# A change to a kernel

A Trainium2 kernel in raw Bass. Each change is traced through the code before it is run; then its result is given, and at the end why.

## The inputs

The reference program's inputs, by name, type and shape:

~~~text
x: float32 [128, 64, 128]
ctx_1024: float32 [128, 64, 128]
mask_BxSxS2_bf0: bool [128, 64, 64]
L0_attn_Wq: float32 [128, 128]
L0_attn_bq: float32 [128]
L0_attn_Wk: float32 [128, 128]
L0_attn_bk: float32 [128]
L0_attn_Wv: float32 [128, 128]
L0_attn_bv: float32 [128]
L0_attn_Wo: float32 [128, 128]
L0_attn_bo: float32 [128]
L0_xattn_Wq: float32 [128, 128]
L0_xattn_Wk: float32 [128, 128]
L0_xattn_Wv: float32 [128, 128]
L0_xattn_Wo: float32 [128, 128]
L0_ffn_W1: float32 [8, 512, 128]
L0_ffn_W2: float32 [8, 128, 512]
L0_ffn_Wr: float32 [8, 128]
~~~

## The kernel

This version passes the check below. Parts that the changes do not touch are left out, as marked.

~~~python
import numpy as np
import concourse.bass as bass
from concourse import mybir
from contextlib import ExitStack
F32, F16, BF16, U8, U32, I32 = (mybir.dt.float32, mybir.dt.float16, mybir.dt.bfloat16, mybir.dt.uint8, mybir.dt.uint32, mybir.dt.int32)
ACT = mybir.ActivationFunctionType
ALU = mybir.AluOpType
AX = mybir.AxisListType
B, S, D = 128, 64, 128
TOK = B * S
P = 128
NT = TOK // P
GT = 4
GTOK = GT * P
G = NT // GT
GB = GTOK // S
HB = GB // 2
E, DFF, FC = 8, 512, 4
# ... lines 19 to 21 left out
IWS = 1.0 / WS
BIG = float(2.0 ** 100)
PAIRS = [(a, b) for a in range(E) for b in range(a + 1, E)]
# ... lines 25 to 31 stand in the diff
RW = ROW // 2
SEG = 16
NX = 24 + P + 3 * NP + 2 + NJ
class Layer:
    def __init__(self, name, heads, cross, w):
        self.name, self.cross = name, cross
        self.dk = D // heads
        self.quads = heads // 4
        self.nh = self.quads * 2
# ... lines 41 to 47 left out
SELF = Layer("self", 8, False, (0, 1, 2, 3))
CROSS = Layer("cross", 16, True, (4, 5, 6, 7))
def wait(eng, sem, value):
    if isinstance(value, int) and value <= 0:
        return
    eng.wait_ge(sem, value)
def wait_apart(eng, sem, value, reached, count):
    value = value if isinstance(value, int) else eng.to_reg(value)
    eng.wait_ge(reached, count)
    wait(eng, sem, value)
# ... lines 58 to 61 left out
def program(nc, x, ctx_in, mask, wstack, biases, w12, wr, const, out):
    ctx = ExitStack()
    with ctx:
        def sb(name, shape, dt):
            return ctx.enter_context(nc.sbuf_tensor(name, shape, dt))
        def sem(name):
            return ctx.enter_context(nc.semaphore(name))
        X = sb("X", [P, NT, D], F32)
        ident = sb("ident", [P, P], F32)
        cst = sb("cst", [P, NX], F32)
        Wf = sb("Wf", [P, 8, D], F32)
# ... lines 73 to 77 left out
        bfull = sb("bfull", [P, 4 * D], F32)
# ... lines 79 to 83 left out
        ones2 = sb("ones2", [P, GTOK], F16)
# ... lines 85 to 103 left out
        for la in (SELF, CROSS):
            vz[la.name] = [sb(f"vz_{la.name}{i}", [P, 2, GT * la.quads, 2, 2, la.dk + 1], F32) for i in range(2)]
        pr2 = sb("pr2", [P, 1024], F32)
# ... lines 107 to 113 stand in the diff
        xs2 = sb("xs2", [P, 2 * GT, D], F32)
        xs = [xs2[:, i * GT:(i + 1) * GT, :] for i in range(2)]
        z = sb("z", [P, GT, D], F32)
        st = sb("st", [P, GT, 6], F32)
# ... lines 118 to 125 left out
        token = rows_out[:, :, D + 2:RW]
        tri = sb("tri", [P, P], F16)
        ident16 = sb("ident16", [P, P], F16)
# ... lines 129 to 141 stand in the diff
        pos = sb("pos", [P, NT], U32)
        place = sb("place", [P, NJ + 1], BF16)
        lot = sb("lot", [P, 2], BF16)
# ... lines 145 to 162 left out
        sh = [qkh, xth2]
        sl = [qkl, xtl2]
        xt = [q[:].rearrange("p (c r) -> p c r", c=2) for q in cth + ctl]
# ... lines 166 to 179 stand in the diff
            sem(n) for n in "pool_ready prep wh_done w_scaled w_high w_low w_split".split())
        var_eps = sem("var_eps")
        ld_c = [sem("ld_c0"), sem("ld_c1")]
        ld_m = [sem("ld_m0"), sem("ld_m1")]
# ... lines 184 to 191 stand in the diff
        ld_t = [sem(f"ld_t{n}") for n in range(4)]
        ld_r = [sem(f"ld_r{n}") for n in range(2)]
        ld_i = [sem(f"ld_i{n}") for n in range(2)]
        put = [[sem(f"put{i}{n}") for n in range(4)] for i in range(2)]
# ... lines 196 to 211 left out
                body(g, g % 2, min(2, G - 1 - g), g // 2)
        def tiles_of(h):
            return bass.ds(h * GT, GT)
# ... lines 215 to 221 stand in the diff
            return vz[la.name][i][S * jp:S * jp + S, b2_, :, jp, :, 0:la.dk]
        @block.sync
        def _(sp):
            sp.dma_start(ident[:], const[:, 0:P]).then_inc(ld_w, 16)
            sp.dma_start(cst[:], const[:, P:P + NX]).then_inc(ld_w, 16)
            sp.dma_start(Wf[:], wstack.rearrange("w p d -> p w d")).then_inc(ld_w, 16)
            sp.dma_start(Wrf[:], wr).then_inc(ld_w, 16)
            sp.dma_start(bfull[0:1, :], biases).then_inc(ld_w, 16)
            sp.dma_start(bfull[1:2, :], biases).then_inc(ld_w, 16)
            for g in range(2):
                sp.dma_start(X[:, g * GT:(g + 1) * GT, :], x_v[g]).then_inc(ld_x[g], 16)
            with sp.Fori(1, G // 2) as j:
                for i in range(2):
                    wait_apart(sp, ld_x[i], 16 * j, ld_x[i], 16)
                    sp.dma_start(X[:, bass.ds((2 * j + i) * GT, GT), :], x_v[bass.ds(2 * j + i, 1)].rearrange("o p t d -> p (o t) d")).then_inc(ld_x[i], 16)
# ... lines 237 to 239 left out
            sp.dma_start(xd.rearrange("(p r) c -> p r c", p=P), blank[:].unsqueeze(1).to_broadcast([P, NTILE, RW])).then_inc(cleared, 16)
            for g in range(2):
                sp.dma_start(cin[g][:], c_v[g]).then_inc(ld_c[g], 16)
                for c in range(2):
                    sp.dma_start(mraw[g][S * c:S * c + S], m_v[g]).then_inc(ld_m[g], 16)
# ... lines 245 to 248 left out
            sc = sems["cross"]
            with sp.Fori(1, G // 2) as j:
                for i in range(2):
# ... lines 252 to 254 left out
                    for c in range(2):
                        sp.dma_start(mraw[i][S * c:S * c + S], m_v[bass.ds(2 * j + i, 1)].rearrange("o q b k -> q (o b) k")).then_inc(ld_m[i], 16)
# ... lines 257 to 291 left out
        def _(pool):
# ... lines 293 to 300 left out
            for la in (SELF, CROSS):
                for v in vz[la.name]:
                    for jp in range(2):
                        for par in range(2):
                            nc.gpsimd.memset(v[S * jp:S * jp + S, par, :, jp, :, la.dk:la.dk + 1], WS).then_inc(pool_ready, 1)
            def stage(g, i, done, transposed):
                if not isinstance(g, int) or g >= 2:
                    wait_apart(pool, transposed, g - 1, pool_ready, POOL_READY)
                nc.gpsimd.tensor_copy(xs[i][:], X[:, bass.ds(g * GT, GT), :]).then_inc(done, 1)
            def inv_std(g, stats_done, before, done):
                wait_apart(pool, stats_done, g + 1, pool_ready, POOL_READY)
                nc.gpsimd.tensor_scalar(ve[:], mv[:, :, 1], EPS, None, ALU.add).then_inc(var_eps, 1)
                pool.wait_ge(var_eps, before + g + 1)
                nc.gpsimd.tensor_tensor(rstd[:], ve[:], mhalf[:], ALU.pow).then_inc(done, 1)
            def convert(g, i):
                wait_apart(pool, ld_m[i], 16 * (g - i) + 32, pool_ready, POOL_READY)
                if not isinstance(g, int) or g >= 2:
                    wait_apart(pool, sems["cross"]["s"], (g - 1) * CROSS.nh, pool_ready, POOL_READY)
                nc.gpsimd.tensor_copy(mbf[i][:], mraw[i][:]).then_inc(mask_done, 1)
            def split(g, i):
                high, low = (whl.rearrange("p (c h d) -> p c h d", h=2, d=P)[:, :, n, :] for n in range(2))
                src = piece[i].rearrange("p (c d) -> p c d", d=P)
                wait_apart(pool, ld_piece[i], 8 * (g - i) + 16, pool_ready, POOL_READY)
                nc.gpsimd.tensor_scalar(src, src, WS, None, ALU.mult).then_inc(w_scaled, 1)
                wait_apart(pool, w_scaled, g + 1, pool_ready, POOL_READY)
                nc.gpsimd.tensor_copy(high, src).then_inc(w_high, 1)
                wait_apart(pool, w_high, g + 1, pool_ready, POOL_READY)
                nc.gpsimd.tensor_tensor(low, src, high, ALU.subtract).then_inc(w_low, 1)
                wait_apart(pool, w_low, g + 1, pool_ready, POOL_READY)
                nc.gpsimd.tensor_copy(W12[:, bass.ds(g * 2 * PIECE, 2 * PIECE)], whl).then_inc(w_split, 1)
            def low_rows(h):
                wait_apart(pool, r_hr, h + 1, pool_ready, POOL_READY)
                nc.gpsimd.tensor_tensor(xhl[:, tiles_of(h), D:2 * D], X[:, tiles_of(h), :], xhl[:, tiles_of(h), 0:D], ALU.subtract).then_inc(r_lr, 1)
            def running(p):
                wait_apart(pool, r_m, p + 1, pool_ready, POOL_READY)
                for t in range(PT):
                    tile = M16[:, tiles_of_pair(p), :][:, t, :]
                    if t:
                        wait_apart(pool, r_s, PT * p + t, pool_ready, POOL_READY)
                        nc.gpsimd.tensor_tensor(S16[:, t, :], S16[:, t - 1, :], tile, ALU.add).then_inc(r_s, 1)
                    elif first_group(p):
                        nc.gpsimd.tensor_copy(S16[:, 0, :], tile).then_inc(r_s, 1)
                    else:
                        wait_apart(pool, r_rank, p, pool_ready, POOL_READY)
                        nc.gpsimd.tensor_tensor(S16[:, 0, :], S16[:, PT - 1, :], tile, ALU.add).then_inc(r_s, 1)
            def send(tiles):
                for t in tiles:
                    if t % SEG == 0 and t >= 2 * SEG:
                        pool.wait_ge(sent[t // SEG - 2], 16 * SEG)
                    nc.gpsimd.indirect_dma_start(out=xd, out_offset=bass.IndirectOffsetOnAxis(ap=pos[:, t:t + 1], axis=0),
                                                 in_=rows_out[:, t, :], in_offset=None).then_inc(sent[t // SEG], 16)
            def attention(la, before, next_opening):
                s = sems[la.name]
                def ahead(g, i):
# ... lines 355 to 371 stand in the diff
                        ahead(g + 2, i)
                    if late:
                        send(SENT_BEFORE[g])
                    if not la.cross and follow == 0:
# ... lines 376 to 383 stand in the diff
                    if late:
                        send(SENT_AFTER[g])
                    if route and i == 1:
                        running(p - 1)
                    if not la.cross:
# ... lines 389 to 394 stand in the diff
            next_opening, next_groups = attention(CROSS, G, None)
            opening, groups = attention(SELF, 0, next_opening)
            opening()
            groups()
# ... lines 399 to 409 stand in the diff
            def give(j, i, more):
                inv_std(j, f_mv, 2 * G, f_rs)
                wait_apart(pool, f_rs, j + 1, pool_ready, POOL_READY)
                nc.gpsimd.tensor_tensor(nmr[:], mneg[:], rstd[:], ALU.mult).then_inc(f_nm, 1)
# ... lines 414 to 434 left out
        def _(pe):
# ... lines 436 to 440 left out
            def attention(la):
                s = sems[la.name]
                us = units(la)
                W = 4 * (la.dk + 1)
                def XT(g, i):
                    pe.wait_ge(s["xs"], g + 1)
                    wait(pe, s["vh"], g)
                    if la.cross:
                        wait(pe, r_xl, g - 3)
# ... lines 450 to 452 left out
                def CT(g, i):
                    pe.wait_ge(ld_c[i], 8 * (g - i) + 16)
                    wait(pe, s["klo"], g)
                    wait(pe, s["zz"], g - 2)
# ... lines 457 to 467 left out
                def Kp(g, i):
# ... lines 469 to 471 left out
                    else:
                        wait(pe, s["zz"], g - 2)
                        proj(M1[:], la.wk, (xth[i][:], xtl[i][:]), 1, s["k"])
                def Vp(g, i):
                    pe.wait_ge(s["ql"], g + 1)
                    src = (cth[i], ctl[i]) if la.cross else (xth[i], xtl[i])
# ... lines 478 to 483 left out
                def scores(g, u, i):
                    n = g * la.nh + u
                    quad, half = us[u]
                    qc, kc = la.classes(quad)
                    wait(pe, s["ex"], n - 1)
# ... lines 489 to 504 left out
                def less_max(g, u):
                    pe.wait_ge(s["mx"], g * la.nh + u + 1)
                    nc.tensor.matmul(SC[u % 2][:].rearrange("p (r k) -> p r k", k=S), negI[:],
                                     mx[u % 2][:].unsqueeze(2).to_broadcast([P, 8, S]),
                                     start=False, stop=True, skip_group_check=True).then_inc(s["inj"], 1)
                def flip(g, u, i):
                    n = g * la.nh + u
                    pe.wait_ge(s["ex"], n + 1)
                    wait(pe, s["ph"], n - 1)
                    for b in range(HB):
                        m = nc.tensor.transpose(TB[u % 2][:, b * P:(b + 1) * P], pr[u % 2][:, b * P:(b + 1) * P], ident[:])
                    m.then_inc(s["t"], 1)
                def values(g, u, i, early=None):
# ... lines 518 to 524 stand in the diff
                        pe.wait_ge(s["vh"], g + 1)
                    for b in range(HB):
# ... lines 527 to 536 stand in the diff
                    m.then_inc(s["at"], 1)
                def O(g, i):
                    pe.wait_ge(s["al"], g + 1)
                    for t in range(GT):
                        c = slice(t * P, (t + 1) * P)
                        m = three(M1[:, c], (ath[:, c], atl[:, c]), (Wh[:, la.wo, :], Wl[:, la.wo, :]), stop=la.cross)
                        if not la.cross:
                            m = nc.tensor.matmul(M1[:, c], ones2[:, 0:P], b2[:, 3 * D:4 * D], start=False, stop=True)
                    m.then_inc(s["o"], 1)
                def RT(h, vh):
                    pe.wait_ge(s["fin"], h + 1)
                    pe.wait_ge(s["vh"], vh)
                    wait(pe, r_xl, h)
# ... lines 550 to 552 left out
                    else:
                        pe.wait_ge(r_lr, h + 1)
                        for t in range(GT):
                            for n in range(2):
                                half = xhl[:, bass.ds(h * GT + t, 1), n * D:(n + 1) * D].rearrange("p o d -> p (o d)")
                                m = nc.tensor.matmul(M0[:, t * P:(t + 1) * P], half, ident16[:], start=n == 0, stop=n == 1)
                    m.then_inc(r_xt, 1)
                def logits(h, dst):
                    pe.wait_ge(r_xl, h + 1)
                    for t in range(GT):
# ... lines 563 to 575 stand in the diff
                    route = la.cross and not (isinstance(g, int) and g < 2)
                    ranked = la.cross and i == 0 and not (isinstance(g, int) and g < 4)
# ... lines 578 to 586 stand in the diff
                            values(g - 1, la.nh - 1, 1 - i)
                        if u + 1 < la.nh:
                            less_max(g, u + 1)
                        elif follow:
# ... lines 591 to 631 left out
                def last_values():
                    values(G - 1, la.nh - 1, 1)
                def last_out():
# ... lines 635 to 648 stand in the diff
            opening(None, None)
            groups()
            opening, groups, closing = attention(CROSS)
            opening(*last)
            groups()
            closing()
            pe.wait_ge(r_lot, 1)
            nc.tensor.matmul(bank[0][0:1, 0:NJ], lot[:, 0:1], place[:, 0:NJ], start=True, stop=True).then_inc(r_word, 1)
# ... lines 657 to 697 left out
            def turn(j, half, word, last):
                base = offsets(word, 0)
                for k in range(4):
                    i, q, follow = 4 * j + k, 4 * half + k, not (last and k == 3)
                    if k == 3 and follow:
                        word = carried()
                    if follow:
                        ahead = offsets(word, (k + 1) % 4)
# ... lines 706 to 717 left out
            first = offsets(word, 0)
# ... lines 719 to 727 left out
        def _(act):
            act.wait_ge(ld_w, 96)
            nc.scalar.activation(Wh[:], Wf[:], ACT.Copy, scale=WS).then_inc(wh_done, 1)
            def attention(la):
# ... lines 732 to 744 left out
                def classes(g, i, part):
                    act.wait_ge(s["qh"], g + 1)
                    act.wait_ge(s["kh"], g + 1)
                    for c in part:
                        src, dst, c = (qh, qzh[i], c) if c < 4 else (kh, kz[la.name][0][i], c - 4)
# ... lines 750 to 760 left out
                def ex(g, u):
                    act.wait_ge(s["inj"], g * la.nh + u + 1)
                    nc.scalar.activation(pr[u % 2][:], SC[u % 2][:], ACT.Exp).then_inc(s["ex"], 1)
                def ph(g, u):
                    act.wait_ge(s["t"], g * la.nh + u + 1)
                    nc.scalar.activation(pt[u % 2][:], TB[u % 2][:], ACT.Copy).then_inc(s["ph"], 1)
                def ah(g):
                    act.wait_ge(s["at"], g + 1)
                    nc.scalar.activation(ath[:], M1[:], ACT.Copy).then_inc(s["ah"], 1)
                def high_rows(h):
                    act.wait_ge(s["fin"], h + 1)
                    nc.scalar.activation(xhl[:, tiles_of(h), 0:D], X[:, tiles_of(h), :], ACT.Copy).then_inc(r_hr, 1)
                def rh(h):
                    act.wait_ge(r_xt, h + 1)
# ... lines 775 to 786 stand in the diff
                            ex(g, u + 1)
                        elif follow:
                            ex(g + 1, 0)
                        if follow:
# ... lines 791 to 826 left out
                def last_out():
                    ah(G - 1)
# ... lines 829 to 837 left out
            opening, groups, last_out = attention(SELF)
# ... lines 839 to 873 left out
        def _(dve):
            links = [0]
            def link(ins):
                links[0] += 1
                ins.then_inc(prep, 1)
                dve.wait_ge(prep, links[0])
# ... lines 880 to 895 left out
            def attention(la):
                s = sems[la.name]
                us = units(la)
                W = 4 * (la.dk + 1)
                def low(dst, psum, high, scale, done):
                    nc.vector.scalar_tensor_tensor(out=dst, in0=psum, scalar=scale, in1=high, op0=ALU.mult, op1=ALU.subtract).then_inc(done, 1)
                def xl(g, i):
                    dve.wait_ge(s["xh"], g + 1)
                    nc.vector.tensor_tensor(xtl[i][:], M0[:], xth[i][:], ALU.subtract).then_inc(s["xl"], 1)
                def cl(g, i):
                    dve.wait_ge(s["ch"], g + 1)
                    nc.vector.tensor_tensor(ctl[i][:], M1[:], cth[i][:], ALU.subtract).then_inc(s["cl"], 1)
# ... lines 908 to 912 left out
                def classes(g, i, part):
                    dve.wait_ge(s["ql"], g + 1)
                    dve.wait_ge(s["klo"], g + 1)
                    for c in part:
                        src, dst, c = (ql, qzl[i], c) if c < 4 else (kl, kz[la.name][1][i], c - 4)
# ... lines 918 to 922 left out
                def top(g, u):
                    n = g * la.nh + u
# ... lines 925 to 943 stand in the diff
                    dve.wait_ge(s["ah"], g + 1)
                    nc.vector.tensor_tensor(atl[:], M1[:], ath[:], ALU.subtract).then_inc(s["al"], 1)
                def xg(g):
                    return X[:, bass.ds(g * GT, GT), :]
                def stats(g):
                    dve.wait_ge(s["o"], g + 1)
                    nc.vector.scalar_tensor_tensor(out=z[:], in0=M1[:].rearrange("p (t d) -> p t d", t=GT), scalar=IWS, in1=xg(g),
                                                   op0=ALU.mult, op1=ALU.add).then_inc(s["zz"], 1)
# ... lines 952 to 955 left out
                def rl(h):
                    dve.wait_ge(r_xh, h + 1)
                    nc.vector.tensor_tensor(rtl, M0[:], rth, ALU.subtract).then_inc(r_xl, 1)
                def body(g, i, follow, p):
# ... lines 960 to 981 stand in the diff
                            top(g + 1, u + 2 - la.nh)
                        if follow:
                            if u == slot(la, "QK"):
                                qkl(g + 1, 1 - i)
                        if u == slot(la, "AT") and not first:
# ... lines 987 to 999 stand in the diff
                        if follow >= 2:
                            if u == slot(la, "XT"):
                                xl(g + 2, i)
                            if la.cross and u == slot(la, "CT"):
# ... lines 1004 to 1010 stand in the diff
                def opening(last):
                    of_q, *of_k = la.class_slots.values()
# ... lines 1013 to 1029 left out
                    top(0, 1)
                    if la.cross:
                        last["finish"]()
# ... lines 1033 to 1044 stand in the diff
                    keep(G - 1, 1, NPAIR - 1, last_lg[1])
                    select(NPAIR - 1)
# ... lines 1047 to 1053 stand in the diff
                    place_rows(1, 1)
                    words()
                return opening, lambda: over_groups(la, dve, body), closing if la.cross else last
# ... lines 1057 to 1064 left out
            def layer_norm(rs_sem, g, dst, done):
                dve.wait_ge(rs_sem, g + 1)
                for t in range(GT):
                    m = nc.vector.tensor_scalar(dst[:, t, :], z[:, t, :], mv[:, t, 0:1], rstd[:, t:t + 1], ALU.subtract, ALU.mult)
                m.then_inc(done, 1)
            low_index = cst[:, 16:24].unsqueeze(1).to_broadcast([P, PT, E])
# ... lines 1071 to 1079 stand in the diff
                steps_done = [0]
                def then(ins, last=False):
                    steps_done[0] += 1
                    if last:
                        ins.then_inc(r_m, 1)
                    else:
                        ins.then_inc(r_pick, 1)
                        dve.wait_ge(r_pick, PICKS * p + steps_done[0])
                dve.wait_ge(r_keep, 2 * p + 2)
# ... lines 1089 to 1106 left out
            def running_on(p):
                dve.wait_ge(r_m, p + 1)
                dve.wait_ge(r_rank, p)
                for t in range(PT):
                    if t:
                        dve.wait_ge(r_s, PT * p + t)
                    nc.vector.tensor_tensor(S16[:, t, :], S16[:, (t - 1) % PT, :], M16[:, PT * p + t, :], ALU.add).then_inc(r_s, 1)
            def keep(h, i, p, src):
                dve.wait_ge(r_lg, h + 1)
                wait(dve, r_m, p)
                nc.vector.tensor_copy(LG[:, i * GT:(i + 1) * GT, :], by_expert(src)).then_inc(r_keep, 1)
            def of_class(p, src):
# ... lines 1119 to 1125 stand in the diff
                nc.vector.tensor_reduce(ranks[:, tiles_of_pair(p)], product, AX.X, ALU.add).then_inc(r_r, 1)
            def gates_of(c):
                dve.wait_ge(r_ex, c + 1)
                ts = chunk(c)
# ... lines 1130 to 1136 left out
                link(nc.vector.tensor_tensor(gates[:, ts, 0], g0, d, ALU.add))
                link(nc.vector.tensor_tensor(gates[:, ts, 1], g1, d, ALU.subtract))
            def capacity(c):
# ... lines 1140 to 1153 stand in the diff
                ts = slice(chunk(c).start + part * n, chunk(c).start + (part + 1) * n)
                def wide(v):
                    return v.unsqueeze(1).to_broadcast([P, n, NP])
# ... lines 1157 to 1159 left out
                else:
                    link(nc.vector.tensor_tensor(f, ranks[:, ts].unsqueeze(2).to_broadcast([P, n, NP]), wide(room), ALU.is_ge))
                    link(nc.vector.tensor_tensor(f, f, wide(more), ALU.mult))
                    link(nc.vector.tensor_tensor(f, f, wide(start), ALU.add))
                    link(nc.vector.tensor_tensor(f, f, M16[:, ts, :], ALU.mult))
# ... lines 1165 to 1173 stand in the diff
            nc.vector.memset(ones_c, 1.0).then_inc(r_r, 1)
            opening, groups, last = attention(SELF)
            opening(None)
# ... lines 1177 to 1181 left out
            def low(i, q):
                dve.wait_ge(f_s, i + 1)
                nc.vector.tensor_tensor(sl[q % 2][:], s32[q % 2], sh[q % 2][:], ALU.subtract).then_inc(f_sl, 1)
            def mix(i, q, e):
# ... lines 1186 to 1189 left out
                z4, add = zr[q // 4][:, q % 4, :], (zr if e else xa)[q // 4][:, q % 4, :]
                nc.vector.scalar_tensor_tensor(out=z4, in0=bank[4 + q % 4][:, e * P:(e + 1) * P], scalar=row_gate[q // 4][:, q % 4, e:e + 1],
                                               in1=add, op0=ALU.mult, op1=ALU.add).then_inc(f_z if e else f_a, 1)
# ... lines 1193 to 1195 left out
            def moments(j):
# ... lines 1197 to 1203 left out
                nc.vector.tensor_scalar(mneg[:], mv[:, :, 0], -1.0, None, ALU.mult).then_inc(f_mv, 1)
# ... lines 1205 to 1229 left out
            mix(NTILE - 1, 3, 1)
            spread(NTILE - 1, 3)
            moments(NJ - 1)
# ... lines 1233 to 1242 stand in the diff
           L0_attn_bo, L0_xattn_Wq, L0_xattn_Wk, L0_xattn_Wv, L0_xattn_Wo, L0_ffn_W1, L0_ffn_W2, L0_ffn_Wr):
    import concourse.bacc as bacc
    from concourse.bass_utils import run_bass_kernel_spmd
# ... lines 1246 to 1252 left out
    const = np.zeros((P, P + NX), np.float32)
    const[:, 0:P] = np.eye(P)
    for la in (SELF, CROSS):
        head = np.arange(P) // la.dk
        quad, pair, second = head // 4, head % 4 // 2, head % 2
# ... lines 1258 to 1260 left out
    const[:, P + 16:P + 24] = np.arange(E) - E
    const[:, P + 24:2 * P + 24] = np.triu(np.ones((P, P)), 1) - 1
    o = 2 * P + 24
# ... lines 1264 to 1271 stand in the diff
    arrays = {
        "x": np.asarray(x), "ctx_in": np.asarray(ctx_1024), "mask": np.asarray(mask_BxSxS2_bf0),
        "wstack": wstack, "biases": biases,
# ... lines 1275 to 1280 left out
    for name, a in arrays.items():
        feeds[f"{name}_dram"] = np.ascontiguousarray(a)
        args.append(nc.dram_tensor(f"{name}_dram", a.shape, mybir.dt.from_np(a.dtype), kind="ExternalInput").ap())
    args.append(nc.dram_tensor("out_dram", (B, S, D), F32, kind="ExternalOutput").ap())
    program(nc, *args)
    return run_bass_kernel_spmd(nc, [feeds], core_ids=[0]).results[0]["out_dram"]
~~~

## The check

Each version is built for the chip and then run in the instruction-level simulator with its race detector on. The run must end, and the outputs must be finite and agree with the reference within bounds. A version can fail by a data race, a semaphore race, a deadlock, NaN or inf, wrong values, a read of memory that it has not written, or a refusal by the build. The simulator fills memory that was never written with NaN and refuses most reads of bytes that still belong to an earlier tile.

## Change 1, to the kernel above

~~~diff
--- before.py
+++ after.py
@@ -25,7 +25,7 @@
 NP = len(PAIRS)
 NTILE = 4 * ((TOK // P + NP - 1 + 3) // 4)
 NJ = NTILE // 4
-GA = 10
+CHUNKS = (0, 10, 16)
 PT = 2 * GT
 NPAIR = G // 2
 ROW = 2 * D + 8
@@ -107,7 +107,7 @@
         pr = [pr2[:, i * 512:(i + 1) * 512] for i in range(2)]
         pt = [sb(f"pt{i}", [P, 512], F32) for i in range(2)]
         mx = [sb(f"mx{i}", [P, 8], BF16) for i in range(2)]
-        rc = [sb(f"rc{i}", [P, HB, 4], F32) for i in range(2)]
+        rc = [sb(f"rc{i}", [P, GB, 4], F32) for i in range(2)]
         at = [sb(f"at{i}", [P, GT, D], F32) for i in range(2)]
         ath = sb("ath", [P, GTOK], F16)
         atl = sb("atl", [P, GTOK], F16)
@@ -129,13 +129,13 @@
         vz_flat = [v[:].rearrange("p a n b c e -> p (a n b c e)") for v in vz["self"]]
         M16 = vz_flat[0].bitcast(F16)[:, 0:NP * NT].rearrange("p (t c) -> p t c", c=NP)
         rth, rtl = (vz_flat[1].bitcast(F16)[:, n * GTOK:(n + 1) * GTOK] for n in range(2))
-        found = vz_flat[1][:, GTOK:GTOK + 2 * GA * NP].rearrange("p (t c) -> p t c", c=NP)
+        found = vz_flat[1][:, GTOK:GTOK + 20 * NP].rearrange("p (t c) -> p t c", c=NP)
         S16 = blow[:].bitcast(F16)[:, 0:PT * NP].rearrange("p (t c) -> p t c", c=NP)
         product = blow[:, PT * NP // 2:PT * NP // 2 + PT * NP].rearrange("p (t c) -> p t c", c=NP)
         left, same = (bfull[:, n * PT * E:(n + 1) * PT * E].rearrange("p (t e) -> p t e", e=E) for n in range(2))
-        best, first, next_best, second, lesser, both, key = (bfull[:, 380 + PT * n:380 + PT * (n + 1)] for n in range(7))
-        LG = bfull[:, 440:440 + PT * E].rearrange("p (t e) -> p t e", e=E)
-        tab = bfull[:, 2 * PT * E:2 * PT * E + 9 * NP].rearrange("p (n c) -> p n c", c=NP)
+        best, first, next_best, second, lesser, both, key = (bfull[:, 440 + PT * n:440 + PT * (n + 1)] for n in range(7))
+        LG = Wf[:].rearrange("p w d -> p (w d)")[:, 10 * NT:10 * NT + PT * E].rearrange("p (t e) -> p t e", e=E)
+        tab = bfull[:, 2 * PT * E:2 * PT * E + 11 * NP].rearrange("p (n c) -> p n c", c=NP)
         gap, turned, ranks, odds, share, gate0, gate1, shift, base = (
             Wf[:].rearrange("p w d -> p (w d)")[:, n * NT:(n + 1) * NT] for n in range(9))
         blocks = Wf[:].rearrange("p w d -> p (w d)")[:, 9 * NT:9 * NT + NP].bitcast(I32)
@@ -166,14 +166,14 @@
         psum = ctx.enter_context(nc.psum_tensor("psum", [P, 8 * 512], F32))
         bank = [psum[:, i * 512:(i + 1) * 512] for i in range(8)]
         SC, TB, PVB, M0, M1 = bank[0:2], bank[2:4], bank[4:6], bank[6], bank[7]
-        lead = PVB[1][:, 144:]
+        lead = [PVB[1][:, 288:], PVB[0][:, 288:]]
         last_lg, last_rk = SC, TB
         def by_expert(v):
             return v[:, 0:GT * E].rearrange("p (t e) -> p t e", e=E)
         def by_class(v):
             return v[:, 0:PT * NP].rearrange("p (t c) -> p t c", c=NP)
         def totals(v):
-            return v[:, PT * NP:PT * NP + NP]
+            return v[:, 0:NP]
         ld_x = [sem("ld_x0"), sem("ld_x1")]
         ld_w, ld_piece = sem("ld_w"), [sem("ld_piece0"), sem("ld_piece1")]
         pool_ready, prep, wh_done, w_scaled, w_high, w_low, w_split = (
@@ -184,8 +184,8 @@
         mask_done = sem("mask_done")
         NAMES = ("xs xt xh xl ct ch cl q qh ql k kh klo kl kz v vh s mx inj ex t ph pv rc nm at ah al o zz st mv rs fin").split()
         sems = {la.name: {n: sem(f"{la.name}_{n}") for n in NAMES} for la in (SELF, CROSS)}
-        r_xt, r_xh, r_xl, r_lg, r_hr, r_lr, r_pick, r_m, r_s, r_rank, r_r, r_prod, r_keep, r_ex, r_pos, r_lot, r_word, r_tab, r_id, cleared = (sem(n) for n in (
-            "r_xt r_xh r_xl r_lg r_hr r_lr r_pick r_m r_s r_rank r_r r_prod r_keep r_ex r_pos r_lot r_word r_tab r_id cleared".split()))
+        r_xt, r_xh, r_xl, r_lg, r_hr, r_lr, r_pick, r_m, r_s, r_rank, r_r, r_prod, r_keep, r_ex, r_pos, r_lot, r_word, r_tab, r_id, r_count, cleared = (sem(n) for n in (
+            "r_xt r_xh r_xl r_lg r_hr r_lr r_pick r_m r_s r_rank r_r r_prod r_keep r_ex r_pos r_lot r_word r_tab r_id r_count cleared".split()))
         sent = [sem(f"sent{n}") for n in range(NT // SEG)]
         f_h, f_si, f_s, f_sl, f_y, f_xs, f_a, f_z, f_st, f_ag, f_mv, f_rs, f_nm, f_fin = (sem(n) for n in (
             "f_h f_si f_s f_sl f_y f_xs f_a f_z f_st f_ag f_mv f_rs f_nm f_fin".split()))
@@ -215,7 +215,8 @@
         def tiles_of_pair(p):
             return bass.ds(p * PT, PT)
         def chunk(c):
-            return slice(0, GA * GT) if c == 0 else slice(GA * GT, NT)
+            return slice(CHUNKS[c] * GT, CHUNKS[c + 1] * GT)
+        first_tables = CHUNKS[1] + 2
         def vsrc(la, b2_, jp):
             return M0[S * b2_:S * b2_ + S, :].rearrange("p (n j c d) -> p n j c d", j=2, c=2, d=la.dk)[:, :, jp]
         def vdst(la, i, b2_, jp):
@@ -355,17 +356,17 @@
                     if not la.cross:
                         wait_apart(pool, ld_x[i], 8 * (g - i) + 16, pool_ready, POOL_READY)
                     stage(g, i, s["xs"], s["xt"])
-                    if la.cross:
-                        convert(g, i)
                 def opening():
                     if la.cross:
                         pool.wait_ge(sems["self"]["xt"], G)
                         pool.wait_ge(sems["self"]["fin"], 2)
-                    ahead(0, 0)
-                    ahead(1, 1)
+                    for g in range(2):
+                        ahead(g, g)
+                        if la.cross:
+                            convert(g, g)
                 def body(g, i, follow, p):
                     route = la.cross and not (isinstance(g, int) and g < 2)
-                    late = la.cross and isinstance(g, int) and g >= GA + 2
+                    late = la.cross and isinstance(g, int) and g >= first_tables
                     if route:
                         low_rows(g - 2)
                     if follow >= 2:
@@ -376,8 +377,10 @@
                         next_opening()
                     if not first_group(g):
                         inv_std(g - 1, s["mv"], before, s["rs"])
-                    if late and g == GA + 2:
-                        pool.wait_ge(r_lr, GA)
+                    if la.cross and follow >= 2:
+                        convert(g + 2, i)
+                    if late and g == first_tables:
+                        pool.wait_ge(r_lr, CHUNKS[1])
                         pool.wait_ge(r_id, 1)
                         pool.wait_ge(cleared, 16)
                         pool.wait_ge(r_pos, 2)
@@ -389,6 +392,8 @@
                         split(g, i)
                 def groups():
                     over_groups(la, pool, body)
+                    if la.cross:
+                        low_rows(G - 2)
                     inv_std(G - 1, s["mv"], before, s["rs"])
                 return opening, groups
             pool.wait_ge(pool_ready, POOL_READY)
@@ -399,11 +404,10 @@
             pool.wait_ge(sems["self"]["fin"], G)
             nc.gpsimd.iota(token, pattern=[[P, NT], [0, 2]], base=0, channel_multiplier=1).then_inc(r_id, 1)
             next_groups()
-            for h in range(G - 2, G):
-                low_rows(h)
+            low_rows(G - 1)
             pool.wait_ge(r_lr, G)
             pool.wait_ge(r_pos, 4)
-            send(range(GA * GT, NT))
+            send(range(chunk(1).start, chunk(1).stop))
             def take(j, i):
                 wait_apart(pool, ld_r[i], 8 * (j - i) + 16, pool_ready, POOL_READY)
                 nc.gpsimd.tensor_tensor(xa[i], row16[i][:, :, 0:D], row16[i][:, :, D:2 * D], ALU.add).then_inc(f_xs, 1)
@@ -518,7 +522,13 @@
                     n = g * la.nh + u
                     quad, half = us[u]
                     pe.wait_ge(s["ph"], n + 1)
-                    wait(pe, s["nm"], n - 1)
+                    if not la.cross:
+                        wait(pe, s["nm"], n - 1)
+                        dst = PVB[u % 2]
+                    else:
+                        if u % 2 == 0:
+                            wait(pe, s["nm"], g * (la.nh // 2) + u // 2 - 1)
+                        dst = PVB[u // 2 % 2][:, u % 2 * HB * W:]
                     if early:
                         early()
                     if u == 0:
@@ -527,10 +537,10 @@
                         bb = half * HB + b
                         c = slice(b * P, (b + 1) * P)
                         v = vz[la.name][i][:, bb % 2, (bb // 2) * la.quads + quad].rearrange("p j c d -> p (j c d)")
-                        m = nc.tensor.matmul(PVB[u % 2][:, b * W:(b + 1) * W], pt[u % 2][:, c], v, start=True, stop=True)
+                        m = nc.tensor.matmul(dst[:, b * W:(b + 1) * W], pt[u % 2][:, c], v, start=True, stop=True)
                     m.then_inc(s["pv"], 1)
                 def AT(g, i):
-                    pe.wait_ge(s["nm"], (g + 1) * la.nh)
+                    pe.wait_ge(s["nm"], (g + 1) * (la.nh // 2 if la.cross else la.nh))
                     pe.wait_ge(s["klo"], min(g + 3, G) if isinstance(g, int) else g + 3)
                     for t in range(GT):
                         m = nc.tensor.transpose(M1[:, t * P:(t + 1) * P], at[i][:, t, :], ident[:])
@@ -563,13 +573,13 @@
                         rows = [q[:, t * P:(t + 1) * P] for q in (rth, rtl)]
                         m = three(by_expert(dst)[:, t, :], rows, (Wrh[:], Wrl[:]), skip_group_check=True)
                     m.then_inc(r_lg, 1)
-                def rank(p, dst, total=False):
+                def count(dst):
+                    nc.tensor.matmul(totals(dst), ones2[:, 0:P], S16[:, PT - 1, :], start=True, stop=True, skip_group_check=True).then_inc(r_count, 1)
+                def rank(p, dst):
                     pe.wait_ge(r_s, PT * (p + 1))
                     flat = dst[:, 0:PT * NP]
                     nc.tensor.matmul(flat, tri[:], M16[:, tiles_of_pair(p), :].rearrange("p t c -> p (t c)"), start=True, stop=False, skip_group_check=True)
                     m = nc.tensor.matmul(flat, ones2[:, 0:P], S16.rearrange("p t c -> p (t c)"), start=False, stop=True, skip_group_check=True)
-                    if total:
-                        m = nc.tensor.matmul(totals(dst), ones2[:, 0:P], S16[:, PT - 1, :], start=True, stop=True, skip_group_check=True)
                     m.then_inc(r_rank, 1)
                 def body(g, i, follow, p):
                     first = first_group(g)
@@ -578,9 +588,13 @@
                     for u in range(la.nh):
                         flip(g, u, i)
                         if ranked and u == slot(la, "RANK"):
-                            values(g, u - 1, i, lambda: rank(p - 2, lead, isinstance(g, int) and g == GA + 2))
+                            values(g, u - 1, i, lambda: rank(p - 2, lead[0]))
                         elif route and u == slot(la, "LG"):
-                            values(g, u - 1, i, lambda: logits(g - 2, lead))
+                            def narrow():
+                                if isinstance(g, int) and g == first_tables:
+                                    count(lead[1][:, GT * E:])
+                                logits(g - 2, lead[1])
+                            values(g, u - 1, i, narrow)
                         elif u > 0:
                             values(g, u - 1, i)
                         elif not first:
@@ -635,14 +649,17 @@
                     AT(G - 1, 1)
                     O(G - 1, 1)
                 def closing():
+                    last_values()
                     RT(G - 2, G)
-                    last_values()
+                    AT(G - 1, 1)
                     rank(NPAIR - 2, last_rk[0])
                     logits(G - 2, last_lg[0])
-                    last_out()
+                    O(G - 1, 1)
                     RT(G - 1, G)
                     logits(G - 1, last_lg[1])
-                    rank(NPAIR - 1, last_rk[1], True)
+                    pe.wait_ge(r_s, PT * NPAIR)
+                    count(last_rk[1][:, PT * NP:])
+                    rank(NPAIR - 1, last_rk[1])
                 return opening, lambda: over_groups(la, pe, body), closing if la.cross else (last_values, last_out)
             pe.wait_ge(prep, PREP)
             opening, groups, last = attention(SELF)
@@ -775,12 +792,12 @@
                     wait(act, r_lg, h)
                     nc.scalar.activation(rth, M0[:], ACT.Copy).then_inc(r_xh, 1)
                 def odds_of(c):
-                    act.wait_ge(r_m, GA // 2 if c == 0 else NPAIR)
+                    act.wait_ge(r_m, CHUNKS[c + 1] // 2)
                     nc.scalar.activation(odds[:, chunk(c)], gap[:, chunk(c)], ACT.Exp, scale=IWS).then_inc(r_ex, 1)
                 def body(g, i, follow, p):
                     route = la.cross and not (isinstance(g, int) and g < 2)
                     for u in range(la.nh):
-                        if la.cross and u == 0 and isinstance(g, int) and g == GA + 2:
+                        if la.cross and u == 0 and isinstance(g, int) and g == first_tables:
                             odds_of(0)
                         ph(g, u)
                         if u + 1 < la.nh:
@@ -925,19 +942,22 @@
                     dve.wait_ge(s["s"], n + 1)
                     nc.vector.tensor_reduce(mx[u % 2][:], SC[u % 2][:].rearrange("p (r k) -> p r k", k=S), AX.X, ALU.max).then_inc(s["mx"], 1)
                 def norm(g, u, i):
-                    n = g * la.nh + u
                     quad, half = us[u]
-                    dve.wait_ge(s["pv"], n + 1)
-                    pv = PVB[u % 2][:, 0:HB * W].rearrange("p (b jc e) -> p b jc e", b=HB, jc=4)
-                    nc.vector.reciprocal(rc[u % 2][:], pv[:, :, :, la.dk]).then_inc(s["rc"], 1)
+                    many = 2 * HB if la.cross else HB
+                    dve.wait_ge(s["pv"], g * la.nh + u + 1)
+                    n = g * (la.nh // 2) + u // 2 if la.cross else g * la.nh + u
+                    k = (u // 2 if la.cross else u) % 2
+                    raw = PVB[k][:, 0:many * W]
+                    recip = rc[k][:, 0:many]
+                    nc.vector.reciprocal(recip, raw.rearrange("p (b jc e) -> p b jc e", b=many, jc=4)[:, :, :, la.dk]).then_inc(s["rc"], 1)
                     dve.wait_ge(s["rc"], n + 1)
+                    ts = slice(0, GT) if la.cross else slice(half * 2, half * 2 + 2)
                     for c in range(2):
                         for b2_ in range(2):
                             rows = slice(S * c, S * c + S)
-                            src = PVB[u % 2][rows, 0:HB * W].rearrange("p (t b j c e) -> p t b j c e", t=HB // 2, b=2, j=2, c=2)[:, :, b2_, :, c, 0:la.dk]
-                            r = rc[u % 2][rows].rearrange("p (t b) (j c) -> p t b j c", b=2, c=2)[:, :, b2_, :, c].unsqueeze(3).to_broadcast([S, HB // 2, 2, la.dk])
-                            dst = at[i][S * b2_:S * b2_ + S, half * 2:half * 2 + 2, :].rearrange(
-                                "p t (c n j e) -> p t c n j e", c=2, n=la.quads, j=2)[:, :, c, quad]
+                            src = raw[rows].rearrange("p (t b j c e) -> p t b j c e", t=many // 2, b=2, j=2, c=2)[:, :, b2_, :, c, 0:la.dk]
+                            r = recip[rows].rearrange("p (t b) (j c) -> p t b j c", b=2, c=2)[:, :, b2_, :, c].unsqueeze(3).to_broadcast([S, many // 2, 2, la.dk])
+                            dst = at[i][S * b2_:S * b2_ + S, ts, :].rearrange("p t (c n j e) -> p t c n j e", c=2, n=la.quads, j=2)[:, :, c, quad]
                             m = nc.vector.tensor_tensor(dst, src, r, ALU.mult)
                     m.then_inc(s["nm"], 1)
                 def al(g):
@@ -960,22 +980,23 @@
                     first = first_group(g)
                     route = la.cross and not (isinstance(g, int) and g < 2)
                     ranked = la.cross and i == 0 and not (isinstance(g, int) and g < 4)
-                    tables = la.cross and isinstance(g, int) and g == GA + 2
+                    tables = la.cross and isinstance(g, int) and g == first_tables
                     for u in range(la.nh):
                         if u == slot(la, "O") + 1 and not first:
                             stats(g - 1)
-                        if ranked and u == slot(la, "RANK"):
+                        if ranked and u == slot(la, "RANK") + 1:
                             dve.wait_ge(s["pv"], g * la.nh + u)
-                            of_class(p - 2, lead)
+                            of_class(p - 2, lead[0])
+                        if route and u == slot(la, "LG") + 1:
+                            dve.wait_ge(s["pv"], g * la.nh + u)
                             if tables:
-                                whole(lead)
-                        if route and u == slot(la, "LG"):
-                            dve.wait_ge(s["pv"], g * la.nh + u)
-                            keep(g - 2, i, p - 1, lead)
-                        if u > 0:
-                            norm(g, u - 1, i)
-                        elif not first:
-                            norm(g - 1, la.nh - 1, 1 - i)
+                                whole(0, lead[1][:, GT * E:])
+                            keep(g - 2, i, p - 1, lead[1])
+                        if not la.cross or u % 2 == 0:
+                            if u > 0:
+                                norm(g, u - 1, i)
+                            elif not first:
+                                norm(g - 1, la.nh - 1, 1 - i)
                         if u + 2 < la.nh:
                             top(g, u + 2)
                         elif follow:
@@ -987,13 +1008,12 @@
                             al(g - 1)
                         if tables and u == 1:
                             gates_of(0)
-                        if ranked and u == slot(la, "OWN"):
+                        if ranked and u == slot(la, "RANK") + 1:
                             own_rank(p - 2)
-                            if tables:
-                                capacity(0)
-                        if tables and u == slot(la, "OWN") + 1:
+                        if tables and u == slot(la, "LG") + 1:
+                            capacity(0)
                             place_rows(0, 0)
-                        if tables and u == slot(la, "OWN") + 2:
+                        if tables and u == slot(la, "LG") + 2:
                             place_rows(0, 1)
                         if route and u == slot(la, "RT"):
                             rl(g - 2)
@@ -1004,7 +1024,7 @@
                                 cl(g + 2, i)
                         if follow and u in la.class_slots:
                             classes(g + 1, 1 - i, la.class_slots[u])
-                        if u == slot(la, "O") + 1 and not first:
+                        if u == slot(la, "FIN") and not first:
                             finish(g - 1)
                     if route and i == 1:
                         select(p - 1)
@@ -1033,12 +1053,12 @@
                 last = {"norm": lambda: norm(G - 1, la.nh - 1, 1), "al": lambda: al(G - 1),
                         "stats": lambda: stats(G - 1), "finish": lambda: finish(G - 1)}
                 def closing():
+                    last["norm"]()
                     rl(G - 2)
-                    last["norm"]()
                     last["al"]()
-                    last["stats"]()
                     of_class(NPAIR - 2, last_rk[0])
                     own_rank(NPAIR - 2)
+                    last["stats"]()
                     keep(G - 2, 0, NPAIR - 1, last_lg[0])
                     last["finish"]()
                     rl(G - 1)
@@ -1047,7 +1067,7 @@
                     running_on(NPAIR - 1)
                     gates_of(1)
                     of_class(NPAIR - 1, last_rk[1])
-                    whole(last_rk[1])
+                    whole(1, last_rk[1][:, PT * NP:])
                     own_rank(NPAIR - 1)
                     capacity(1)
                     place_rows(1, 0)
@@ -1071,9 +1091,10 @@
             o = 24 + P
             code, steps = cst[:, o:o + NP], cst[:, o + NP:o + 3 * NP]
             lane_rows = cst[:, o + 3 * NP:o + 3 * NP + 1]
-            room, start, ends, more, shifted, ones_c, past, past_b = (tab[:, n] for n in (0, 1, 2, 4, 5, 6, 7, 8))
-            ends_both = tab[:, 2:4].rearrange("p n c -> p (n c)")
-            past_both = tab[:, 7:9].rearrange("p n c -> p (n c)")
+            room, start, more, shifted, ones_c = (tab[:, n] for n in (0, 1, 5, 6, 7))
+            ends = [tab[:, 2 + c] for c in range(2)]
+            past = tab[:, 8]
+            ends_all, past_all = (tab[:, n:n + 2].rearrange("p n c -> p (n c)") for n in (2, 8))
             def each(v):
                 return v.unsqueeze(2).to_broadcast([P, PT, E])
             def select(p):
@@ -1119,7 +1140,8 @@
                 dve.wait_ge(r_rank, p + 1)
                 dve.wait_ge(r_r, p + 1)
                 nc.vector.tensor_tensor(product, M16[:, tiles_of_pair(p), :], by_class(src), ALU.mult).then_inc(r_prod, 1)
-            def whole(src):
+            def whole(c, src):
+                dve.wait_ge(r_count, c + 1)
                 link(nc.vector.tensor_scalar(blocks, totals(src), float(P - 1), None, ALU.add))
             def own_rank(p):
                 dve.wait_ge(r_prod, p + 1)
@@ -1140,14 +1162,14 @@
                 link(nc.vector.tensor_scalar(blocks, blocks, 7, None, ALU.arith_shift_right))
                 if c == 0:
                     link(nc.vector.tensor_scalar(room, blocks, float(P), None, ALU.mult))
-                    link(nc.vector.tensor_tensor_scan(tab[:, 2], ones_c, room, 0.0, ALU.mult, ALU.add))
-                    link(nc.vector.tensor_tensor(start, tab[:, 2], room, ALU.subtract))
+                    link(nc.vector.tensor_tensor_scan(ends[0], ones_c, room, 0.0, ALU.mult, ALU.add))
+                    link(nc.vector.tensor_tensor(start, ends[0], room, ALU.subtract))
                 else:
                     link(nc.vector.tensor_scalar(shifted, blocks, float(P), None, ALU.mult))
                     link(nc.vector.tensor_tensor(more, shifted, room, ALU.subtract))
                     link(nc.vector.tensor_tensor_scan(past, ones_c, more, 0.0, ALU.mult, ALU.add))
-                    link(nc.vector.tensor_scalar(tab[:, 3], past, tab[:, 2, NP - 1:NP], None, ALU.add))
-                    link(nc.vector.tensor_tensor(more, tab[:, 3], shifted, ALU.subtract))
+                    link(nc.vector.tensor_scalar(ends[c], past, ends[c - 1][:, NP - 1:NP], None, ALU.add))
+                    link(nc.vector.tensor_tensor(more, ends[c], shifted, ALU.subtract))
                     link(nc.vector.tensor_tensor(more, more, start, ALU.subtract))
             def place_rows(c, part):
                 n = (chunk(c).stop - chunk(c).start) // 2
@@ -1165,9 +1187,9 @@
                 link(nc.vector.tensor_reduce(base[:, ts], f, AX.X, ALU.add))
                 nc.vector.tensor_tensor(pos[:, ts], base[:, ts], ranks[:, ts], ALU.add).then_inc(r_pos, 1)
             def words():
-                link(nc.vector.tensor_scalar(past_both, ends_both, lane_rows, None, ALU.is_le))
-                link(nc.vector.tensor_tensor(past_both, past_both, steps, ALU.mult))
-                link(nc.vector.tensor_reduce(best[:, 0:1], past_both, AX.X, ALU.add))
+                link(nc.vector.tensor_scalar(past_all, ends_all, lane_rows, None, ALU.is_le))
+                link(nc.vector.tensor_tensor(past_all, past_all, steps, ALU.mult))
+                link(nc.vector.tensor_reduce(best[:, 0:1], past_all, AX.X, ALU.add))
                 nc.vector.tensor_scalar(lot[:, 0:1], best[:, 0:1], 1.0, None, ALU.add).then_inc(r_lot, 1)
                 dve.wait_ge(r_word, 1)
                 nc.vector.tensor_copy(tabw[0:1, :], bank[0][0:1, 0:NJ]).then_inc(r_tab, 1)
@@ -1233,10 +1255,10 @@
 POOL_READY = 5 + 4 * 4 + 4
 PREP = 12
 PICKS = 15
-SENT_BEFORE = {12: range(0), 13: range(4, 12), 14: range(15, 24), 15: range(28, 37)}
-SENT_AFTER = {12: range(0, 4), 13: range(12, 15), 14: range(24, 28), 15: range(37, 40)}
-SLOTS = {"self": {"QK": 0, "V": 1, "AT": 1, "O": 2, "XT": 3},
-         "cross": {"QK": 0, "V": 2, "AT": 3, "O": 4, "XT": 5, "CT": 6, "HIGH": 1, "RANK": 2, "OWN": 3, "RT": 4, "LG": 6}}
+SENT_BEFORE = {12: range(0), 13: range(4, 10), 14: range(15, 22), 15: range(28, 35)}
+SENT_AFTER = {12: range(0, 4), 13: range(10, 15), 14: range(22, 28), 15: range(35, 40)}
+SLOTS = {"self": {"QK": 0, "V": 1, "AT": 1, "O": 2, "XT": 3, "FIN": 3},
+         "cross": {"QK": 0, "V": 2, "AT": 3, "O": 4, "XT": 5, "CT": 6, "FIN": 7, "HIGH": 1, "RT": 3, "RANK": 3, "LG": 5}}
 def slot(la, what):
     return SLOTS[la.name][what]
 def kernel(x, ctx_1024, mask_BxSxS2_bf0, L0_attn_Wq, L0_attn_bq, L0_attn_Wk, L0_attn_bk, L0_attn_Wv, L0_attn_bv, L0_attn_Wo,
@@ -1264,8 +1286,8 @@
     first, second = (np.array([pair[n] for pair in PAIRS]) for n in range(2))
     rows = E * first + second
     const[:, o:o + NP] = rows - 9 * E
-    const[:, o + NP:o + 2 * NP] = np.append(np.diff(rows), rows[0] - rows[-1])
-    const[:, o + 2 * NP:o + 3 * NP] = np.append(np.diff(rows), 0)
+    steps = [np.append(np.diff(rows), last) for last in [rows[0] - rows[-1]] * 1 + [0]]
+    const[:, o + NP:o + 3 * NP] = np.concatenate(steps)
     const[:, o + 3 * NP] = np.arange(P) * P
     lanes = np.arange(NTILE)
     const[lanes, P + NX - NJ + lanes // 4] = float(E) ** (2 * (lanes % 4))
~~~

### Trace

1. Inventory, in diff order.
 - `CHUNKS = (0, 10, 16)` replaces `GA`.
 - `rc` grows to `[P, GB, 4]`. `found` takes `20 * NP`.
 - `best..key` move to bfull 440. `LG` moves to Wf. `tab` gets 11 rows.
 - `lead` becomes `[PVB[1][:, 288:], PVB[0][:, 288:]]`. `totals` starts at 0.
 - Semaphore `r_count` is new. `chunk` now reads `CHUNKS`, and `first_tables` is new.
 - Pool: `convert` moves out of `ahead`; `low_rows(G - 2)` moves before the last `inv_std`.
 - PE: cross `values` fill one PVB bank per two units; `AT` waits for half as many `nm`; `count` leaves `rank`; `closing` is reordered.
 - ACT: constants only.
 - DVE: paired `norm`, moved `of_class`/`keep`/`whole`/`own_rank`/`capacity`/`place_rows`/`finish`, new `closing` order.
 - `past` is renumbered, `ends` becomes a list, the SENT ranges and SLOTS change, and `steps` is rebuilt.

2. Sizes. NP = 28, PT = 8, NT = 64, GT = 4, HB = 4, GB = 8. Cross has 16 heads: dk = 8, quads 4, nh 8, W = 36. A pair of units takes 2·4·36 = 288 columns. `by_class` takes 224, and 288 + 224 = 512, exactly one bank. `lead[1][:, 32:]` with `totals` covers columns 320 to 348. In bfull, `left` and `same` end at 128, `tab` covers 128 to 436, and `best..key` 440 to 496 of 512. In Wf, `blocks` covers 576 to 604 and `LG` 640 to 704 of 1024. `found` covers 512 to 1072 of 2·8·2·2·17 = 1088 floats, above rth/rtl, which end at 512. Within one buffer, none of these ranges overlaps another.

3. Can PE overwrite a PVB bank that `norm` still reads? Let m = 4g + u//2 be the pair; its bank is m%2, since 4g is even. At even u PE waits `nm >= m - 1`, so pair m−2, the last user of the bank, is finished. For g=0,u=4 the wait is 1; for g=7,u=0 it is 27 (pair 26 done); for g=15,u=6 it is 62. Odd u fills columns 144 to 288 of a bank already owned. `norm` runs at u = 2, 4, 6 and the next 0 with unit u−1, waiting `pv >= g*8 + u`, which covers both units. PE's next unit is then in the other bank, so PE and DVE do not meet in one bank.

4. Values of the paired `norm`: `raw` has 8 blocks of 36; t = 4, b = 2, j = 2, c = 2, e = 9 gives 288. `recip` is `[P,8,4]`, and `ts` is all four tiles. PE's block is `bb = half * HB + b` at offset u%2·144, so the layout is right if the two units of a pair are halves 0 and 1 of one quad. `units` is in left-out lines; this rests on its order. The output slice is p,t,j,e, four dimensions. Each multiply has a single PSUM input, with `r` in SBUF.

5. `AT` waits `(g + 1) * 4`; each group gives four `nm` increments. The self-to-cross hand-over: cross g=0 waits for nothing, but PE's `opening(*last)` carries self's `AT(G - 1, 1)`, which waits for all self norms.

6. Rank region. RANK = 3: PE calls `values(g, 2)` with the early rank into PVB[1]. Its wait is nm >= 4g, so the previous group's pair 3 in that bank is read. DVE reads it at u = 4 after `pv >= 8g + 4`, that is, after units 2 and 3 into the same bank. PE's next write there, unit 6, waits nm >= 4g+2, issued by DVE after `of_class`. `own_rank` follows in the same u and waits `r_prod`.

7. Logits region. LG = 5: `values(g, 4)`, bank PVB[0], waits nm >= 4g+1, so pair 0 is read. At g=12 `count` comes first, then `logits`. Does the start of logits spoil the totals? As the Trainium skill's PSUM page says, a first matmul clears bits over the bank, not data, and count's group is already complete. DVE reads at u = 6 after `pv >= 8g + 6`; the next PVB[0] write waits nm >= 4g+3.

8. `count` reads S16 row PT−1 after `rank(4)` waited r_s 40. `running(5)` overwrites it only after r_m 6, which needs the g=13 logits, later on PE. `whole(0)` waits r_count 1, and `capacity(0)` follows it at u = 6. `place_rows(0,1)` falls at u = 7, where r_pos reaches 2.

9. Deadlock at g=12? Pool performs `inv_std(11)`, then `convert(14)` (cross s >= 13·8 = 104), then waits r_pos 2. DVE's place work at u = 6 and 7 needs no later Pool step; `finish(11)` at u = 7 needs rs from the already issued `inv_std(11)`. `convert(g+2)` waits for all of group g's scores, and PE's u = 3 and 5 extras need from Pool only steps that stand before it, such as running from earlier Pool bodies and this body's `low_rows`. The sends cover 0–4, 4–10, 10–15, 15–22, 22–28, 28–35, 35–40, without a gap.

10. RT now shares slot 3 with AT. They use M0 and M1. DVE runs `al` before `rl`; neither PE call waits on the other's reader within this u, and XT at 5 waits `r_xl` g−1 for M0. `finish` at u = 7 still precedes the next group's stats, and RT for g−2 at slot 3 of g needs a finish from body g−1.

11. Closing. PE: unit 7, RT(14), AT(15), rank(6), logits(14), O(15). DVE: norm(15,7), rl(14), al(15), of_class(6), own_rank, stats(15), keep, finish. Each wait names an earlier step opposite: AT needs nm 64, rank needs r_s 56 from Pool's body 15, logits needs r_xl 15, O needs al 16, stats needs o 16. The final `count` puts totals at TB[1] 224 to 252; `rank` then writes 0 to 224, and DVE reads both after r_rank 8.

12. Pool's `low_rows(14)` now stands before `inv_std(15)`, and waits `r_hr` 15. Does ACT issue `high_rows(14)` without first needing finish(15)? Its input is fin 15, from body 15's u = 7. ACT's place for it is in left-out, unchanged lines; if it followed `rh(15)`, a cycle would arise, but no printed line shows that.

13. Tables: `ends` rows 2 and 3, `past` row 8, `past_all` rows 8 and 9, `ones_c` row 7, all separate. `ends_all` and `past_all` have 2·28 elements, matching `steps`, whose values equal the old ones.

14. Weighing. No printed line yields a fault. The riskiest new access is rank and logits sharing banks with paired values, closed by `wait(pe, s["nm"], g * (la.nh // 2) + u // 2 - 1)` and DVE's `pv` waits. What remains open is the order of `units` and ACT's tail. The forecast is a pass.

Verdict before the run: it passes the check (chance of passing: 80 in 100).

### Result

The version passed the check. It also gave the right result on a Trainium2 chip.

## Why change 1 passed

A near version failed with a data race:

~~~text
PsumBankConflict: PSUM bank conflict (core 0): DVE READ(psum) and the earlier PE WRITE(psum) both use PSUM bank 3, partitions 0-31, and nothing orders them: the earlier instruction is PE instruction #5906 and engine DVE is only synchronized with PE instructions through #5905.
Prior Instruction I-5608 :  PE Matmult out=[dt.float32@psum_set+1760:[[4096, 128], [1, 28]]] in=[dt.float16@blow_set+196:[[1024, 128], [1, 28]], dt.float16@ones2_set:[[512, 128], [1, 128]]] start_tensor_calc=True stop_tensor_calc=True tile_size=(128, 128) tile_position=(0, 0)  update:S[r_count]++1
[cut]
~~~

From that version to this one:

~~~diff
--- before.py
+++ after.py
@@ -658,6 +658,7 @@
                     RT(G - 1, G)
                     logits(G - 1, last_lg[1])
+                    pe.wait_ge(r_s, PT * NPAIR)
+                    count(last_rk[1][:, PT * NP:])
                     rank(NPAIR - 1, last_rk[1])
-                    count(last_rk[1][:, PT * NP:])
                 return opening, lambda: over_groups(la, pe, body), closing if la.cross else (last_values, last_out)
             pe.wait_ge(prep, PREP)
~~~

The easiest place to break was the end of `closing`. There `count(last_rk[1][:, PT * NP:])` and `rank(NPAIR - 1, last_rk[1])` write one PSUM bank: `last_rk` is `TB`, so `TB[1]` is bank 3, with rank in columns 0 to 224 and the totals in 224 to 252.

DVE's `of_class(NPAIR - 1, last_rk[1])` reads that bank after `r_rank` 8. Only the next call, `whole(1, ...)`, waits for `r_count` 2. In the near version count came after rank, so `r_rank` 8 did not cover it.

The message fits: the PE write is at psum offset 1760 = 3·512 + 224, updates `r_count`, and is PE #5906, while DVE is synchronized only through #5905. That is likely rank's last matmul, and the DVE reader is likely the `product` multiply; the cut text does not name it.

In this version count stands before rank. Per the Trainium skill's TensorE page matmuls complete in program order, so the increment on rank's last matmul also covers count. The added `pe.wait_ge(r_s, PT * NPAIR)` gives count its S16 rows, since it now precedes rank's own wait for 64.

The deciding rule, from the message with the skill's PSUM page, is that two engines' accesses to different columns of one bank and quadrant still conflict when nothing orders them. At g = 12, count precedes logits and DVE waits for `pv` 8g + 6, which covers it.

The trace in hindsight. The forecast was right. Step 11 decided it: it placed count before rank and let DVE read after `r_rank` 8, though it did not say that the reverse order would conflict. Step 14 called a different bank the riskiest.

Step 5 is false in "cross g=0 waits for nothing": that holds at u = 0 and 2, but u = 4 waits for `nm` 1 and u = 6 for 2. Step 13 is false in "all separate": `past` is row 8, the first row of `past_all`; the overwrite comes after `capacity(1)` has used it.

Step 4 rested on the unseen `units`, step 5 on the left-out part of `opening`, step 12 on ACT's left-out tail. The pass, with the right result on the chip, settles these doubts for this version.

To carry over. When a matmul into a shared PSUM bank is split off with its own semaphore, check that the first reader of any column in that bank waits for an increment on that matmul or on a later one of the same engine.
